# A change to a kernel

A Trainium2 kernel in Tile for eight cores. Each change is traced through the code before it is run; then its result is given, and at the end why.

## The inputs

From the reference program:

~~~python
kernel_name = 'mk_perceiver_d1_seqx_r4_1a2707'
~~~

The reference program's inputs, by name, type and shape, before any split over the cores:

~~~text
x: bfloat16 [4, 256, 256]
ctx_768: bfloat16 [4, 4096, 192]
L0_xattn_wq: bfloat16 [256, 256]
L0_xattn_bq: bfloat16 [256]
L0_xattn_wk: bfloat16 [256, 192]
L0_xattn_bk: bfloat16 [256]
L0_xattn_wv: bfloat16 [256, 192]
L0_xattn_bv: bfloat16 [256]
L0_xattn_wo: bfloat16 [256, 256]
L0_xattn_bo: bfloat16 [256]
L0_attn_w_qkv: bfloat16 [256, 768]
L0_attn_b_qkv: bfloat16 [768]
L0_attn_w_out: bfloat16 [256, 256]
L0_attn_b_out: bfloat16 [256]
L0_ffn_Wr: bfloat16 [256, 16]
L0_ffn_br: bfloat16 [16]
L0_ffn_W1: bfloat16 [16, 256, 1024]
L0_ffn_b1: bfloat16 [16, 1024]
L0_ffn_W2: bfloat16 [16, 1024, 256]
L0_ffn_b2: bfloat16 [16, 256]
~~~

## The kernel

This version passes the check below.

~~~python
import numpy as np
import ml_dtypes
import concourse.bass as bass
import concourse.tile as tile
from concourse import mybir
BF = mybir.dt.bfloat16
F32 = mybir.dt.float32
AF = mybir.ActivationFunctionType
ALU = mybir.AluOpType
ALL = [list(range(8))]
EPS = 1e-5
SEL = 672
NWARM = 7
LIMIT = 60.0
ND = 6
def input_shard_spec():
    b = ("core_a", "core_b")
    return {
        "x": (b, None, None),
        "ctx_768": (b, None, None),
        "L0_xattn_wq": ("hbm", None),
        "L0_xattn_bq": ("hbm",),
        "L0_xattn_wk": ("hbm", None),
        "L0_xattn_bk": ("hbm",),
        "L0_xattn_wv": ("hbm", None),
    }
def _consts():
    c = np.zeros((128, 652), np.float32)
    p = np.arange(128)
    c[p, p] = 1.0
    c[p, 128 + 127 - p] = 1.0
    c[p, 256 + p // 16] = 0.25
    c[p, 392 + (p // 16) % 4] = 0.25
    c[[0, 32], 396:524] = 1.0
    c[:, 524:652] = 1.0
    q = np.arange(64)
    key = np.arange(128)[:, None]
    c[:, 264:328] = np.where(np.where(key < 32, q + key + 1, np.abs(q - (key - 32))) <= 32, 0.0, -1e30)
    c[:, 328:392] = np.where(np.abs(32 + q - key) <= 32, 0.0, -1e30)
    return c
def _sels():
    out = np.zeros((2, 128, SEL), np.float32)
    for h in range(2):
        o = out[h]
        for s in range(160):
            half, d = (1 - h, s) if s < 32 else (h, s - 32)
            if s < 128:
                if d < 64:
                    o[half * 64 + d, s] = 1.0
                else:
                    o[half * 32 + d - 64, 128 + s] = 1.0
            else:
                o[half * 32 + d - 96, 256 + s - 128] = 1.0
            if half == 0:
                o[127 - d, 288 + s] = 1.0
            else:
                o[d, 448 + s] = 1.0
        r = np.arange(64)
        o[r, 608 + (63 - r if h == 0 else r)] = 1.0
    return np.concatenate([out[0], out[1]], axis=1)
def kernel(tc, ins, outs):
    nc = tc.nc
    bf = ml_dtypes.bfloat16
    cst_d = nc.inline_tensor(_consts().astype(bf), name="cst_d")
    sel_d = nc.inline_tensor(_sels().astype(bf), name="sel_d")
    pid = nc.partition_id()
    with tc.sbuf_pool(name="flagp", bufs=1) as F:
        flag = F.tile([1, 1], mybir.dt.int32, name="flag")
        forward(tc, ins, outs, cst_d, sel_d, pid, flag)
        redo = nc.values_load(flag[0:1, 0:1], min_val=0, max_val=1)
        with tc.If(redo != 0, preferred_fallthrough_block=False):
            forward(tc, ins, outs, cst_d, sel_d, pid, None)
def forward(tc, ins, outs, cst_d, sel_d, pid, flag):
    safe = flag is None
    nc = tc.nc
    out = outs[0]
    v, act, pe, pool = nc.vector, nc.scalar, nc.tensor, nc.gpsimd
    g = lambda n: ins[n]
    from contextlib import ExitStack
    with ExitStack() as st:
        W = st.enter_context(tc.sbuf_pool(name="wp", bufs=1))
        S = st.enter_context(tc.sbuf_pool(name="sp", bufs=1))
        early = tc.sbuf_pool(name="early", bufs=1)
        EP = early.__enter__()
        PS = st.enter_context(tc.psum_pool(name="ps", bufs=2))
        PA = st.enter_context(tc.psum_pool(name="pa", bufs=1))
        PM = st.enter_context(tc.psum_pool(name="pm", bufs=2))
        par = pid % 2
        def misc(shape, dt=F32):
            return PM.tile(shape, dt, name="misc", tag="misc")
        x_t = W.tile([128, 2, 256], BF, name="x_t")
        cst = W.tile([128, 652], BF, name="cst")
        wq_n = EP.tile([128, 256], BF, name="wq_n")
        wk_n = EP.tile([128, 192], BF, name="wk_n")
        wv_n = EP.tile([128, 192], BF, name="wv_n")
        bTb = W.tile([128, 16], BF, name="bTb")
        b1n = W.tile([128, 128], BF, name="b1n")
        ctx_n = EP.tile([128, 32, 192], BF, name="ctx_n")
        ctx_v = g("ctx_768")[0].rearrange("(p k) d -> p k d", k=32)
        sel = W.tile([128, SEL], BF, name="sel")
        wo_n = W.tile([128, 2, 256], BF, name="wo_n")
        wqkv = W.tile([128, 2, 768], BF, name="wqkv")
        wout = W.tile([128, 2, 256], BF, name="wout")
        wr_b = W.tile([128, 2, 16], BF, name="wr_b")
        bo_b = W.tile([128, 256], BF, name="bo_b")
        bout_b = W.tile([128, 256], BF, name="bout_b")
        br_b = W.tile([64, 16], BF, name="br_b")
        b2n = W.tile([128, 256], BF, name="b2n")
        NR = 10 if safe else 12
        W1a = W.tile([128, NR, 2, 1024], BF, name="W1a")
        W2a = W.tile([128, NR, 8, 256], BF, name="W2a")
        xbp = W.tile([128, 256], BF, name="xbp")
        warm = W.tile([128, 512], BF, name="warm")
        v.memset(warm[:], 0.0)
        eps_t = W.tile([128, 1], F32, name="eps_t")
        v.memset(eps_t[:], EPS)
        nc.sync.dma_start(out=x_t[:], in_=g("x")[0].rearrange("(h p) d -> p h d", p=128))
        act.dma_start(out=cst[:], in_=cst_d[:, :])
        nc.sync.dma_start(out=ctx_n[:, 0:4, :], in_=ctx_v[:, 0:4, :])
        act.dma_start(out=wk_n[:], in_=g("L0_xattn_wk")[:, :])
        nc.sync.dma_start(out=wq_n[:], in_=g("L0_xattn_wq")[:, :])
        act.dma_start(out=wv_n[:], in_=g("L0_xattn_wv")[:, :])
        act.preload_act_table_set("natural_log_exp_and_others")
        pool.dma_start(out=bTb[:, 0:1], in_=g("L0_xattn_bq")[:].unsqueeze(1))
        pool.dma_start(out=bTb[:, 1:2], in_=g("L0_xattn_bk")[:].unsqueeze(1))
        V_t = EP.tile([128, 32, 8, 17], BF, name="V_t")
        pool.dma_start(out=bTb[:, 2:4], in_=g("L0_xattn_bv")[:].rearrange("(t p) -> p t", p=128), allow_slow_non_contiguous=True)
        pool.dma_start(out=bTb[:, 4:10], in_=g("L0_attn_b_qkv")[:].rearrange("(t p) -> p t", p=128), allow_slow_non_contiguous=True)
        V2 = W.tile([128, 2, 16, 17], BF, name="V2")
        pool.memset(V_t[:, :, :, 16:17], 1.0)
        pool.memset(V2[:, :, :, 16:17], 1.0)
        pool.memset(b2n[:], 0.0)
        pool.memset(xbp[:], 0.0)
        for c0, c1 in ((4, 8), (8, 16), (16, 24), (24, 32)):
            nc.sync.dma_start(out=ctx_n[:, c0:c1, :], in_=ctx_v[:, c0:c1, :])
        nc.sync.dma_start(out=sel[:], in_=sel_d[:, bass.ds(par * SEL, SEL)])
        nc.sync.dma_start(out=wo_n[:], in_=g("L0_xattn_wo")[:, :].rearrange("(t p) d -> p t d", p=128))
        nc.sync.dma_start(out=wqkv[:], in_=g("L0_attn_w_qkv")[:, :].rearrange("(t p) d -> p t d", p=128))
        nc.sync.dma_start(out=wout[:], in_=g("L0_attn_w_out")[:, :].rearrange("(t p) d -> p t d", p=128))
        nc.sync.dma_start(out=wr_b[:], in_=g("L0_ffn_Wr")[:, :].rearrange("(t p) d -> p t d", p=128))
        nc.sync.dma_start(out=b1n[:], in_=g("L0_ffn_b1")[:, :].rearrange("e (m p) -> (e m) p", p=128))
        nc.sync.dma_start(out=b2n[0:16, :], in_=g("L0_ffn_b2")[:, :])
        nc.sync.dma_start(out=bo_b[:], in_=g("L0_xattn_bo")[:].unsqueeze(0).to_broadcast([128, 256]))
        nc.sync.dma_start(out=bout_b[:], in_=g("L0_attn_b_out")[:].unsqueeze(0).to_broadcast([128, 256]))
        nc.sync.dma_start(out=br_b[:], in_=g("L0_ffn_br")[:].unsqueeze(0).to_broadcast([64, 16]))
        W1s = [W1a[:, e] for e in range(NR)]
        W2s = [W2a[:, e] for e in range(NR)]
        def load_expert(e):
            nc.sync.dma_start(out=W1s[e], in_=g("L0_ffn_W1")[e].rearrange("(k p) h -> p k h", p=128))
            nc.sync.dma_start(out=W2s[e], in_=g("L0_ffn_W2")[e].rearrange("(m p) d -> p m d", p=128))
        for e in range(NR):
            load_expert(e)
        ident = cst[:, 0:128]
        flip = cst[:, 128:256]
        bd = cst[:, 256:264]
        bd4 = cst[:, 392:396]
        on2 = cst[:, 396:524]
        maskE = cst[:, 264:328]
        maskL = cst[:, 328:392]
        ones = cst[:, 524:652]
        def rstd_of(var, n, w, name):
            r = S.tile([n, w, 1], F32, name=name)
            act.activation(out=r[:], in_=var, func=AF.Ln, bias=eps_t[0:n, :], scale=1.0)
            act.activation(out=r[:], in_=r[:], func=AF.Exp, scale=-0.5)
            return r
        def ln_stats(src, n, name):
            bs = S.tile([n, 6], F32, name=name + "_bs")
            mv = S.tile([n, 2], F32, name=name + "_mv")
            v.bn_stats(out=bs[:], in_=src)
            v.bn_aggr(out=mv[:], in_=bs[:])
            return mv
        def ln_apply(src, mv, n, dst, name):
            r = rstd_of(mv[:, 1:2].unsqueeze(1), n, 1, name + "_r")
            v.tensor_scalar(out=dst, in0=src, scalar1=mv[:, 0:1], scalar2=r[:, 0, :], op0=ALU.subtract, op1=ALU.mult)
        def pre(shape, dt=F32):
            return PS.tile(shape, dt, name="pre", tag="ps")
        def keep_warm(n):
            wm = PA.tile([128, 512], F32, name="wm", tag="acc1")
            for _ in range(n):
                pe.matmul(wm[:], lhsT=warm[:, 0:128], rhs=warm[:], start=True, stop=True)
        keep_warm(NWARM)
        xh = EP.tile([128, 2, 256], BF, name="xh")
        bs1 = S.tile([128, 2, 6], F32, name="bs1")
        mv1 = S.tile([128, 2, 2], F32, name="mv1")
        for h in range(2):
            v.bn_stats(out=bs1[:, h, :], in_=x_t[:, h, :])
        for h in range(2):
            v.bn_aggr(out=mv1[:, h, :], in_=bs1[:, h, :])
        r1 = rstd_of(mv1[:, :, 1:2], 128, 2, "r1")
        bT = W.tile([128, 16], F32, name="bT")
        pool.tensor_copy(out=bT[:, 0:2], in_=bTb[:, 0:2])
        wkvT = EP.tile([96, 4, 128], BF, name="wkvT")
        KT = EP.tile([128, 4096], BF, name="KT")
        def w_T(i, w):
            w_ps = pre([96, 2, 128], BF)
            for k in range(2):
                pe.transpose(out=w_ps[:, k, :], in_=w[:, k * 96:(k + 1) * 96], identity=ident)
            act.copy(out=wkvT[:, 2 * i:2 * i + 2, :], in_=w_ps[:])
        def proj(gi):
            t_ps = misc([96, 2, 4, 128], BF)
            for c in range(2):
                for kk in range(4):
                    pe.transpose(out=t_ps[:, c, kk, :], in_=ctx_n[:, gi * 4 + kk, c * 96:(c + 1) * 96], identity=ident)
            cT = EP.tile([96, 2, 512], BF, name="cT", bufs=2)
            v.tensor_copy(out=cT[:], in_=t_ps[:].rearrange("p c k n -> p c (k n)"))
            yield
            k_ps = misc([128, 512])
            for c in range(2):
                pe.matmul(k_ps[:], lhsT=wkvT[:, c, :], rhs=cT[:, c, :], start=(c == 0), stop=(c == 1))
            KTg = KT[:, gi * 512:(gi + 1) * 512]
            if gi == 0:
                act.activation(out=KTg, in_=k_ps[:], func=AF.Identity, bias=bT[:, 1:2], scale=1.0)
            else:
                v.tensor_scalar(out=KTg, in0=k_ps[:], scalar1=bT[:, 1:2], scalar2=None, op0=ALU.add)
            if not safe:
                pool.tensor_tensor(out=ctx_n[:, gi * 4:gi * 4 + 4, 0:128], in0=KTg.rearrange("p (k n) -> p k n", n=128),
                                   in1=KTg.rearrange("p (k n) -> p k n", n=128), op=ALU.mult)
            yield
            v_ps = misc([128, 4, 128])
            for kk in range(4):
                for c in range(2):
                    pe.matmul(v_ps[:, kk, :], lhsT=cT[:, c, kk * 128:(kk + 1) * 128], rhs=wkvT[:, 2 + c, :],
                              start=(c == 0), stop=(c == 1))
            v.tensor_copy(out=V_t[:, gi * 4:gi * 4 + 4, :, 0:16].rearrange("p k i d -> p (k i) d"),
                          in_=v_ps[:].rearrange("p k (i d) -> p (k i) d", d=16))
            yield
        w_T(0, wk_n)
        p0 = proj(0)
        next(p0)
        for h in range(2):
            v.tensor_scalar(out=xh[:, h, :], in0=x_t[:, h, :], scalar1=mv1[:, h, 0:1], scalar2=r1[:, h, :],
                            op0=ALU.subtract, op1=ALU.mult)
        wq_ps = pre([128, 2, 128], BF)
        for k in range(2):
            pe.transpose(out=wq_ps[:, k, :], in_=wq_n[:, k * 128:(k + 1) * 128], identity=ident)
        wqT = EP.tile([128, 2, 128], BF, name="wqT")
        act.copy(out=wqT[:], in_=wq_ps[:])
        xT = EP.tile([128, 2, 256], BF, name="xT")
        QA = EP.tile([128, 4, 128], BF, name="QA")
        QB = EP.tile([128, 4, 64], BF, name="QB")
        QC = EP.tile([128, 8, 64], BF, name="QC")
        def query(lo, hi, parts, alloc):
            n = hi - lo
            xT_ps = alloc([128, 2, n])
            for k in range(2):
                for o, d0, w in parts:
                    for h in range(2):
                        pe.matmul(xT_ps[:, k, o + h * w:o + (h + 1) * w], lhsT=xh[:, h, k * 128:(k + 1) * 128],
                                  rhs=(ident if h else flip)[:, d0:d0 + w], start=True, stop=True)
            (act.copy if lo == 0 else v.tensor_copy)(out=xT[:, :, lo:hi], in_=xT_ps[:])
            q_ps = alloc([128, n])
            for k in range(2):
                pe.matmul(q_ps[:], lhsT=wqT[:, k, :], rhs=xT[:, k, lo:hi], start=(k == 0), stop=(k == 1))
            return q_ps
        def spread(Q, q, n, m, w):
            v.scalar_tensor_tensor(out=Q[:], in0=q.unsqueeze(1).to_broadcast([128, w, n]), scalar=bT[:, 0:1],
                                   in1=m.unsqueeze(2).to_broadcast([128, w, n]), op0=ALU.add, op1=ALU.mult)
        qA = query(0, 128, ((0, 0, 64),), pre)
        spread(QA, qA[:], 128, bd4, 4)
        next(p0)
        w_T(1, wv_n)
        p1 = proj(1)
        next(p1)
        keep_warm(1)
        bnd = W.tile([128, 6], BF, name="bnd")
        if not safe:
            pool.memset(bnd[:], 0.0)
        def bound(j, n, ap):
            v.tensor_reduce(out=bnd[0:n, j:j + 1], in_=ap, axis=mybir.AxisListType.X, op=ALU.max)
        def sq_norms(dst, sq):
            for i, x in enumerate(sq):
                pe.matmul(dst, lhsT=x, rhs=bd, start=(i == 0), stop=(i == len(sq) - 1))
        def shifts(heads, n, tiles, name):
            mx = S.tile([n, len(heads), 4], F32, name="mx_" + name)
            neg = S.tile([n, len(heads)], BF, name="neg_" + name)
            D = EP.tile([n, len(heads), n], BF, name="D_" + name)
            for i, (lhsT, rhs) in enumerate(heads):
                for t in range(tiles):
                    ps = pre([n, 2, 512])
                    for b in range(2):
                        c = (2 * t + b) * 512
                        pe.matmul(ps[:, b, :], lhsT=lhsT, rhs=rhs[:, c:c + 512], start=True, stop=True)
                    v.tensor_reduce(out=mx[:, i, t:t + 1], in_=ps[:].rearrange("p b n -> p (b n)"), axis=mybir.AxisListType.X, op=ALU.max)
            v.tensor_reduce(out=neg[:], in_=mx[:], axis=mybir.AxisListType.X, op=ALU.max)
            v.tensor_scalar(out=neg[:], in0=neg[:], scalar1=-1.0, scalar2=None, op0=ALU.mult)
            v.tensor_tensor(out=D[:], in0=ident[0:n, 0:n].unsqueeze(1).to_broadcast([n, len(heads), n]),
                            in1=neg[:].unsqueeze(2).to_broadcast([n, len(heads), n]), op=ALU.mult)
            return D
        DX = {}
        def shift(dst, X, h0, h1):
            D = DX[X]
            pe.matmul(dst, lhsT=ones[0:D.shape[0], :], rhs=D[:, h0:h1, :].rearrange("p i q -> p (i q)"), start=True, stop=False,
                      skip_group_check=True)
        accs = [PA.tile([128, 512], F32, name="acc%d" % i) for i in range(2)]
        accA = [a[:, 0:136].rearrange("p (i d) -> p i d", d=17) for a in accs]
        accB = [a[:, 136:272].rearrange("p (j d) -> p j d", d=34) for a in accs]
        accC = accs[0][:, 272:408].rearrange("p (j d) -> p j d", d=34)
        started = [False, False]
        def av64(accX, cols, rhs, last):
            for kh in range(2):
                r = slice(64 * kh, 64 * kh + 64)
                pe.matmul(accX[kh], lhsT=cols[r], rhs=rhs[r], start=not started[kh], stop=last, skip_group_check=True)
                started[kh] = True
        def unit_A(kt):
            ps = PS.tile([128, 2, 512], F32, name="ps")
            for rr in range(2):
                r = slice(64 * rr, 64 * rr + 64)
                if safe:
                    shift(ps[:, rr, :], "A", 4 * rr, 4 * rr + 4)
                pe.matmul(ps[:, rr, :], lhsT=KT[r, kt * 128:(kt + 1) * 128],
                          rhs=QA[r].rearrange("p i q -> p (i q)"), start=not safe, stop=True, skip_group_check=safe)
            eS = EP.tile([128, 8, 128], BF, name="eS", bufs=4)
            act.activation(out=eS[:].rearrange("p i q -> p (i q)"), in_=ps[:].rearrange("p b n -> p (b n)"), func=AF.Exp)
            def av():
                for i in range(8):
                    av64([a[:, i, :] for a in accA], eS[:, i, :], V_t[:, kt, i, :], kt == 31)
            return av
        def unit_B(kt):
            ps = PS.tile([128, 2, 512], F32, name="ps")
            if safe:
                for rr in range(2):
                    D = DX["B"]
                    pe.matmul(ps[:, rr, :], lhsT=ones[0:64, :], start=True, stop=False, skip_group_check=True,
                              rhs=D[:, 4 * rr:4 * rr + 4, :].rearrange("p i q -> p (i q)").unsqueeze(1).to_broadcast([64, 2, 256]))
            for b in range(2):
                for rr in range(2):
                    r = slice(64 * rr, 64 * rr + 64)
                    pe.matmul(ps[:, rr, 256 * b:256 * b + 256], lhsT=KT[r, (kt + b) * 128:(kt + b + 1) * 128],
                              rhs=QB[r].rearrange("p i q -> p (i q)"), start=not safe, stop=True, skip_group_check=safe)
            eS = EP.tile([128, 2, 2, 2, 128], BF, name="eS", bufs=4)
            act.activation(out=eS[:].rearrange("p r b j q -> p (r b j q)"), in_=ps[:].rearrange("p b n -> p (b n)"), func=AF.Exp)
            def av():
                for b in range(2):
                    for j in range(4):
                        av64([a[:, j, :] for a in accB], eS[:, j // 2, b, j % 2, :],
                             V_t[:, kt + b, 2 * j:2 * j + 2, :].rearrange("p i d -> p (i d)"), kt + b == 31)
            return av
        def unit_C(kt):
            ps = PS.tile([128, 2, 512], F32, name="ps")
            for b in range(2):
                if safe:
                    shift(ps[:, b, :], "C", 0, 8)
                pe.matmul(ps[:, b, :], lhsT=KT[:, (kt + b) * 128:(kt + b + 1) * 128],
                          rhs=QC[:].rearrange("p i q -> p (i q)"), start=not safe, stop=True, skip_group_check=safe)
            eS = EP.tile([128, 2, 4, 128], BF, name="eS", bufs=4)
            act.activation(out=eS[:].rearrange("p b j q -> p (b j q)"), in_=ps[:].rearrange("p b n -> p (b n)"), func=AF.Exp)
            def av():
                for b in range(2):
                    for j in range(4):
                        pe.matmul(accC[:, j, :], lhsT=eS[:, b, j, :],
                                  rhs=V_t[:, kt + b, 2 * j:2 * j + 2, :].rearrange("p i d -> p (i d)"),
                                  start=(kt + b + j == 0), stop=(kt + b == 31), skip_group_check=True)
            return av
        hold = [None]
        def held(f, *a):
            if hold[0] is None:
                return f(*a)
            with tc.issue_after(hold[0].ins):
                return f(*a)
        def run(units, side, lag=2, wait=0, slots=1):
            pend = []
            def slot():
                nonlocal wait
                if wait > 0:
                    wait -= 1
                else:
                    wait = (next(side, None) or 1) - 1
            for u in units:
                pend.append(held(u))
                slot()
                if len(pend) > lag:
                    pend.pop(0)()
                if slots == 2:
                    slot()
            for p in pend:
                p()
        def chain(*gens):
            for ge in gens:
                yield from ge
        def proj_rest():
            next(p0)
            yield
            next(p1)
            yield
            qBC = query(128, 256, ((0, 64, 32), (64, 96, 32)), misc)
            spread(QB, qBC[:, 0:64], 64, bd4, 4)
            spread(QC, qBC[:, 64:128], 64, bd, 8)
            yield
            next(p1)
            yield
            for gi in range(2, 8):
                for _ in proj(gi):
                    yield
                    if gi > 2:
                        yield
        def gather(mine, every):
            with tc.collective(replica_groups=ALL, shared_outs=[every], sems=1) as cc:
                (recv,) = cc.sems
                cc.remote_dma_broadcast_einops(every, mine, remote_sem=recv, repeat="R p f -> S p R f")
                cc.wait_inc(recv, 16, acquire=[every])
        def normalize(accX, n, dst):
            if n == 128:
                r = S.tile([128, 8, 1], F32, name="rA")
                v.reciprocal(out=r[:], in_=accX[:, :, 16:17])
                v.tensor_tensor(out=dst.rearrange("p (i d) -> p i d", d=16), in0=accX[:, :, 0:16],
                                in1=r[:].to_broadcast([128, 8, 16]), op=ALU.mult)
            else:
                r = S.tile([128, 4, 2], F32, name="rB")
                v.reciprocal(out=r[:], in_=accX.rearrange("p j (i d) -> p j i d", d=17)[:, :, :, 16])
                dd = dst.rearrange("p (j i d) -> p j i d", i=2, d=16)
                for i in range(2):
                    v.tensor_tensor(out=dd[:, :, i, :], in0=accX[64 * i:64 * i + 64, :, 17 * i:17 * i + 16],
                                    in1=r[64 * i:64 * i + 64, :, i:i + 1].to_broadcast([64, 4, 16]), op=ALU.mult)
        orderf = W.tile([64, 64], F32, name="orderf")
        woT = W.tile([128, 2, 256], BF, name="woT")
        b1T = W.tile([128, 16, 8], BF, name="b1T")
        nb1 = W.tile([128, 16, 8], BF, name="nb1")
        b1F = W.tile([128, 16, 8], F32, name="b1F")
        wr_f = W.tile([128, 2, 16], F32, name="wr_f")
        identf = W.tile([128, 128], F32, name="identf")
        ab = W.tile([128, 256], F32, name="ab")
        def later_weights():
            pool.tensor_copy(out=orderf[:], in_=sel[0:64, 608:672])
            pool.tensor_copy(out=wr_f[:], in_=wr_b[:])
            pool.tensor_copy(out=identf[:], in_=ident)
            pool.tensor_copy(out=bT[:, 2:10], in_=bTb[:, 2:10])
            yield
            wo_ps = misc([128, 2, 256], BF)
            for t in range(2):
                for o in range(2):
                    pe.transpose(out=wo_ps[:, t, o * 128:(o + 1) * 128], in_=wo_n[:, o, t * 128:(t + 1) * 128], identity=ident)
            v.tensor_copy(out=woT[:], in_=wo_ps[:])
            b1T_ps = misc([128, 128], BF)
            pe.transpose(out=b1T_ps[:], in_=b1n[:], identity=ident)
            v.tensor_copy(out=b1T[:].rearrange("p e m -> p (e m)"), in_=b1T_ps[:])
            v.tensor_copy(out=b1F[:].rearrange("p e m -> p (e m)"), in_=b1T_ps[:])
            v.memset(b1T[:, :, ND:8], 0.0)
            v.tensor_scalar(out=nb1[:].rearrange("p e m -> p (e m)"), in0=b1T_ps[:], scalar1=-1.0, scalar2=None, op0=ALU.mult)
            yield
            xb_ps = misc([128, 256])
            for t in range(2):
                pe.matmul(xb_ps[:], lhsT=bTb[:, 2 + t:3 + t].to_broadcast([128, 128]), rhs=woT[:, t, :], start=(t == 0), stop=(t == 1))
            xb = EP.tile([64, 256], F32, name="xb")
            v.tensor_tensor(out=xb[:], in0=xb_ps[0:64, :], in1=bo_b[0:64, :], op=ALU.add)
            v.tensor_copy(out=xbp[0:32, :], in_=xb[0:32, :])
            v.tensor_copy(out=xbp[32:64, :], in_=xb[32:64, :])
            v.tensor_tensor(out=xbp[32:64, :], in0=xb[32:64, :], in1=xbp[32:64, :], op=ALU.subtract)
            ab_ps = misc([128, 256])
            for t in range(2):
                pe.matmul(ab_ps[:], lhsT=bTb[:, 8 + t:9 + t].to_broadcast([128, 128]), rhs=wout[:, t, :], start=(t == 0), stop=(t == 1))
            v.tensor_tensor(out=ab[:], in0=ab_ps[:], in1=bout_b[:], op=ALU.add)
            yield
        def bound_x():
            sq = ctx_n[:, 0:20, 128:192]
            pool.tensor_tensor(out=sq[:, 0:8], in0=QA[:].rearrange("p i (a q) -> p (i a) q", q=64),
                               in1=QA[:].rearrange("p i (a q) -> p (i a) q", q=64), op=ALU.mult)
            pool.tensor_tensor(out=sq[:, 8:12], in0=QB[:], in1=QB[:], op=ALU.mult)
            pool.tensor_tensor(out=sq[:, 12:20], in0=QC[:], in1=QC[:], op=ALU.mult)
            yield
            np_ = misc([128, 34, 8])
            for i in range(32):
                sq_norms(np_[:, i, :], [ctx_n[:, i, 0:128]])
            sq_norms(np_[0:64, 32, :], [sq[:, 2 * i, :] for i in range(4)])
            sq_norms(np_[64:128, 32, :], [sq[:, 2 * i + 1, :] for i in range(4)])
            sq_norms(np_[0:64, 33, :], [sq[:, 8 + i, :] for i in range(4)])
            sq_norms(np_[64:128, 33, :], [sq[:, 12 + i, :] for i in range(8)])
            bound(0, 128, np_[:, 0:32, :].rearrange("p i h -> p (i h)"))
            bound(1, 128, np_[:, 32:34, :].rearrange("p i h -> p (i h)"))
            yield
        side = chain(proj_rest(), later_weights()) if safe else chain(proj_rest(), bound_x(), later_weights())
        if safe:
            for _ in range(60):
                if next(side, side) is side:
                    break
            for X, Q, n in (("A", QA, 128), ("B", QB, 64)):
                DX[X] = shifts([(Q[64 * rr:64 * rr + 64, i, :], KT[64 * rr:64 * rr + 64, :]) for rr in range(2) for i in range(4)], n, 4, X)
            DX["C"] = shifts([(QC[:, i, :], KT[:, :]) for i in range(8)], 64, 4, "C")
        units = []
        for kt in range(0, 36, 2):
            if kt < 32:
                units += [lambda kt=kt: unit_A(kt), lambda kt=kt: unit_A(kt + 1)]
            if kt >= 4:
                units += [lambda kt=kt - 4: unit_B(kt)]
        run(units, side)
        oE_m = W.tile([128, 256], BF, name="oE_m")
        oE_all = W.tile([128, 8, 256], BF, name="oE_all", tag="every", bufs=2)
        pool.memset(oE_m[:], 0.0)
        accS = S.tile([128, 272], F32, name="accS")
        v.tensor_copy(out=accS[:], in_=accs[1][:, 0:272])
        v.tensor_tensor(out=accS[:], in0=accs[0][:, 0:272], in1=accS[:], op=ALU.add)
        normalize(accS[:, 0:136].rearrange("p (i d) -> p i d", d=17), 128, oE_m[:, 0:128])
        normalize(accS[:, 136:272].rearrange("p (j d) -> p j d", d=34), 64, oE_m[0:64, 128:256])
        gather(oE_m[:], oE_all[:])
        bat = (pid // 2) * 2
        oT = W.tile([128, 2, 160], BF, name="oT")
        x2T = W.tile([128, 2, 160], BF, name="x2T")
        k2T = W.tile([128, 2, 160], BF, name="k2T")
        def bank(tag):
            def f(shape, dt=F32):
                if tag == "misc":
                    return misc(shape, dt)
                return (PS if tag == "ps" else PA).tile(shape, dt, name="t_" + tag, tag=tag)
            return f
        def x1_head(a, c0, n):
            p = a([n, 256])
            pe.matmul(p[:], lhsT=on2[:, 0:n], rhs=xbp[:], start=True, stop=False)
            pe.matmul(p[:], lhsT=sel[:, 288 + c0:288 + c0 + n], rhs=x_t[:, 0, :], start=False, stop=False)
            pe.matmul(p[:], lhsT=sel[:, 448 + c0:448 + c0 + n], rhs=x_t[:, 1, :], start=False, stop=False)
            return p
        def x1_tail(p, c0, n):
            for s in range(2):
                pe.matmul(p[:], lhsT=oT[:, s, c0:c0 + n], rhs=woT[:, s, :], start=False, stop=(s == 1))
        def transpose_x(a, src, n, dst):
            tp = a([128, 2, n], BF)
            for k in range(2):
                pe.transpose(out=tp[:, k, :], in_=src[:, k * 128:(k + 1) * 128], identity=ident[0:n, 0:n])
            v.tensor_copy(out=dst, in_=tp[:])
        def block(blk, a1, a2, own, sources, c0, n, xc0, q0, k0, nk, mask, gaps):
            fast = blk == 1
            gaps = iter(gaps)
            gap = lambda: next(gaps)
            def add_bias(out, in_, b):
                if fast:
                    act.activation(out=out, in_=in_, func=AF.Identity, bias=b, scale=1.0)
                else:
                    v.tensor_scalar(out=out, in0=in_, scalar1=b, scalar2=None, op0=ALU.add)
            def copy(out, in_):
                if fast:
                    act.copy(out=out, in_=in_)
                else:
                    v.tensor_copy(out=out, in_=in_)
            p = x1_head(a2, c0, n)
            yield gap()
            nw = 128 if blk == 0 else 32
            op = a1([128, 2, nw])
            for s in range(2):
                for j, (lo, k, sc) in enumerate(sources):
                    hold[0] = pe.matmul(op[:, s, :], lhsT=own[0:k, bass.ds(bat + s, 1), lo:lo + 128].rearrange("p o f -> p (o f)"),
                              rhs=sel[0:k, sc:sc + nw], start=(j == 0), stop=(j == len(sources) - 1))
            v.tensor_copy(out=oT[:, :, xc0:xc0 + nw], in_=op[:])
            yield gap()
            x1_tail(p, c0, n)
            mv = ln_stats(p[:], n, "ln2_%d" % blk)
            x1q = W.tile([n, 256], F32, name="x1q%d" % blk)
            yield gap()
            xh2 = W.tile([n, 256], BF, name="xh2_%d" % blk)
            ln_apply(p[:], mv, n, xh2[:], "ln2_%d" % blk)
            v.tensor_tensor(out=x1q[:], in0=p[:], in1=ab[0:n, :], op=ALU.add)
            yield gap()
            transpose_x(a1, xh2, n, x2T[:, :, c0:c0 + n])
            yield gap()
            qp = a2([128, 2, 2, n])
            qo = q0 - c0
            Q2 = W.tile([128, 2, 4, 64], BF, name="Q2_%d" % blk)
            for t in range(2):
                for w in range(2):
                    for k in range(2):
                        pe.matmul(qp[:, t, w, :], lhsT=wqkv[:, k, w * 256 + t * 128:w * 256 + t * 128 + 128],
                                  rhs=x2T[:, k, c0:c0 + n], start=(k == 0), stop=(k == 1))
            for t in range(2):
                v.scalar_tensor_tensor(out=Q2[:, t], in0=qp[:, t, 0, qo:qo + 64].unsqueeze(1).to_broadcast([128, 4, 64]),
                                       scalar=bT[:, 4 + t:5 + t], in1=bd4.unsqueeze(2).to_broadcast([128, 4, 64]),
                                       op0=ALU.add, op1=ALU.mult)
                add_bias(k2T[:, t, c0:c0 + n], qp[:, t, 1, :], bT[:, 6 + t:7 + t])
            if blk == 0:
                yield gap()
            if safe:
                mx2 = S.tile([64, 2, 2, 4], F32, name="mx2_%d" % blk)
                neg2 = S.tile([64, 16], BF, name="neg2_%d" % blk)
                D2 = S.tile([64, 16, 64], BF, name="D2_%d" % blk)
                for t in range(2):
                    for rr in range(2):
                        r = slice(64 * rr, 64 * rr + 64)
                        sq = a1([64, 4, nk])
                        for i in range(4):
                            pe.matmul(sq[:, i, :], lhsT=mask[0:nk, :], rhs=ident[0:nk, 0:nk], start=(i == 0), stop=False, skip_group_check=True)
                        for i in range(4):
                            pe.matmul(sq[:, i, :], lhsT=Q2[r, t, i, :], rhs=k2T[r, t, k0:k0 + nk], start=False, stop=True, skip_group_check=True)
                        v.tensor_reduce(out=mx2[:, t, rr, :], in_=sq[:], axis=mybir.AxisListType.X, op=ALU.max)
                v.tensor_scalar(out=neg2[:], in0=mx2[:].rearrange("p t r i -> p (t r i)"), scalar1=-1.0, scalar2=None, op0=ALU.mult)
                v.tensor_tensor(out=D2[:], in0=ident[0:64, 0:64].unsqueeze(1).to_broadcast([64, 16, 64]),
                                in1=neg2[:].unsqueeze(2).to_broadcast([64, 16, 64]), op=ALU.mult)
            if fast:
                sc_ = PS.tile([nk, 2, 512], F32, name="ps")
                ps = [sc_[:, rr, :] for rr in range(2)]
            else:
                ps = [misc([nk, 512]) for rr in range(2)]
            for t in range(2):
                for rr in range(2):
                    pe.matmul(ps[rr][:, 256 * t:256 * t + 256], lhsT=ident[0:nk, 0:nk], rhs=mask[0:nk, :].unsqueeze(1).to_broadcast([nk, 4, 64]),
                              start=(t == 0), stop=False, skip_group_check=True)
                    if safe:
                        h0 = 8 * t + 4 * rr
                        pe.matmul(ps[rr][:, 256 * t:256 * t + 256], lhsT=ones[0:64, 0:nk],
                                  rhs=D2[:, h0:h0 + 4, :].rearrange("p i q -> p (i q)"), start=False, stop=False, skip_group_check=True)
            vp = PA.tile([nk, 256], F32, name="vp", tag="acc%d" % (1 - blk))
            for k in range(2):
                pe.matmul(vp[:], lhsT=x2T[:, k, k0:k0 + nk], rhs=wqkv[:, k, 512:768], start=(k == 0), stop=(k == 1))
            copy(V2[0:nk, blk, :, 0:16], vp[:].rearrange("p (i d) -> p i d", d=16))
            yield gap()
            e = S.tile([nk, 2, 2, 4, 64], BF, name="e2_%d" % blk)
            for t in range(2):
                for rr in range(2):
                    r = slice(64 * rr, 64 * rr + 64)
                    pe.matmul(ps[rr][:, 256 * t:256 * t + 256], lhsT=k2T[r, t, k0:k0 + nk],
                              rhs=Q2[r, t].rearrange("p i q -> p (i q)"), start=False, stop=True, skip_group_check=True)
            for t in range(2):
                if fast:
                    act.activation(out=e[:, t].rearrange("p r i q -> p r (i q)"), in_=sc_[:, :, 256 * t:256 * t + 256], func=AF.Exp)
                else:
                    act.activation(out=e[:, :, t].rearrange("p t i q -> p t (i q)"),
                                   in_=ps[t][:].rearrange("p (t n) -> p t n", t=2), func=AF.Exp)
            yield gap()
            if not safe:
                nl = 96 if blk else 64
                pool.tensor_tensor(out=Q2[:], in0=Q2[:], in1=Q2[:], op=ALU.mult)
                pool.tensor_tensor(out=k2T[:, :, k0:k0 + nl], in0=k2T[:, :, k0:k0 + nl], in1=k2T[:, :, k0:k0 + nl], op=ALU.mult)
            acc2 = PA.tile([128, 2, 4, 34], F32, name="acc2", tag="acc%d" % (1 - blk))
            o2 = S.tile([64, 2, 4, 2, 16], BF, name="o2_%d" % blk)
            r2 = S.tile([128, 2, 4, 2], F32, name="r2_%d" % blk)
            for t in range(2):
                for j in range(4):
                    pe.matmul(acc2[:, t, j, :], lhsT=e[:, t, j // 2, 2 * (j % 2):2 * (j % 2) + 2, :].rearrange("p i q -> p (i q)"),
                              rhs=V2[0:nk, blk, 8 * t + 2 * j:8 * t + 2 * j + 2, :].rearrange("p i d -> p (i d)"),
                              start=(t + j == 0), stop=True, skip_group_check=True)
            ac = acc2[:].rearrange("p t j (i d) -> p (t j) i d", d=17)
            v.reciprocal(out=r2[:].rearrange("p t j i -> p (t j) i"), in_=ac[:, :, :, 16])
            for i in range(2):
                v.tensor_tensor(out=o2[:].rearrange("p t j i d -> p (t j) i d")[:, :, i, :], in0=ac[64 * i:64 * i + 64, :, i, 0:16],
                                in1=r2[64 * i:64 * i + 64].rearrange("p t j i -> p (t j) i")[:, :, i:i + 1].to_broadcast([64, 8, 16]), op=ALU.mult)
            yield gap()
            if not safe:
                n2 = a2([128, 2, 2, 8])
                for t in range(2):
                    sq_norms(n2[0:nl, 0, t, :], [k2T[:, t, k0:k0 + nl]])
                    sq_norms(n2[0:64, 1, t, :], [Q2[:, t, i, :] for i in range(4)])
                bound(2 + 2 * blk, nl, n2[0:nl, 0].rearrange("p t h -> p (t h)"))
                bound(3 + 2 * blk, 64, n2[0:64, 1].rearrange("p t h -> p (t h)"))
            o2T = S.tile([128, 2, 64], BF, name="o2T_%d" % blk)
            transpose_x(a1, o2[:].rearrange("p t j i d -> p (t j i d)"), 64, o2T[:])
            po = a2([64, 256])
            pe.matmul(po[:], lhsT=identf[0:n, qo:qo + 64], rhs=x1q[:], start=True, stop=False)
            yield gap()
            for s in range(2):
                last = pe.matmul(po[:], lhsT=o2T[:, s, :], rhs=wout[:, s, :], start=False, stop=(s == 1))
            if blk == 0:
                with tc.issue_after(last.ins):
                    keep_warm(6)
            mv3 = ln_stats(po[:], 64, "ln3_%d" % blk)
            yield gap()
            xf = S.tile([64, 256], F32, name="x3f%d" % blk)
            ln_apply(po[:], mv3, 64, xf[:], "ln3_%d" % blk)
            x2 = W.tile([64, 256], F32, name="x2_%d" % blk)
            copy(x2[:], po[:])
            yield gap()
            yield from (moe_E if blk == 0 else moe_L)(a1, a2, x2, xf)
        C_T = W.tile([128, 2, 16], F32, name="C_T")
        C_n = W.tile([128, 256], BF, name="C_n")
        def to_experts(blk, a1, a2, xf):
            tp = a1([128, 2, 64])
            for k in range(2):
                pe.transpose(out=tp[:, k, :], in_=xf[:, k * 128:(k + 1) * 128], identity=orderf[:])
            x3T = S.tile([128, 2, 64], BF, name="x3T%d" % blk)
            v.tensor_copy(out=x3T[:], in_=tp[:])
            x3f = S.tile([128, 2, 64], F32, name="x3Tf%d" % blk)
            v.tensor_copy(out=x3f[:], in_=tp[:])
            return x3T, x3f
        def logits(blk, a, x3f):
            lp = a([64, 16])
            for k in range(2):
                pe.matmul(lp[:], lhsT=x3f[:, k, :], rhs=wr_f[:, k, :], start=(k == 0), stop=(k == 1))
            lg = S.tile([64, 16], F32, name="lg%d" % blk)
            v.tensor_tensor(out=lg[:], in0=lp[:], in1=br_b[:], op=ALU.add)
            mx = S.tile([64, 8], F32, name="mx%d" % blk)
            v.max(out=mx[:], in_=lg[:])
            nm = S.tile([64, 1], F32, name="nm%d" % blk)
            v.tensor_scalar(out=nm[:], in0=mx[:, 0:1], scalar1=-1.0, scalar2=None, op0=ALU.mult)
            ex = S.tile([64, 16], F32, name="ex%d" % blk)
            sm = S.tile([64, 1], F32, name="sm%d" % blk)
            act.activation(out=ex[:], in_=lg[:], func=AF.Exp, bias=nm[:], scale=1.0, accum_out=sm[:])
            gb = S.tile([64, 128], BF, name="gb%d" % blk)
            v.memset(gb[:], 0.0)
            rs = S.tile([64, 1], F32, name="rs%d" % blk)
            v.reciprocal(out=rs[:], in_=sm[:])
            gt = S.tile([64, 16], F32, name="gt%d" % blk)
            v.scalar_tensor_tensor(out=gt[:], in0=lg[:], scalar=mx[:, 1:2], in1=ex[:], op0=ALU.is_ge, op1=ALU.mult)
            v.tensor_scalar(out=gb[:, 0:16], in0=gt[:], scalar1=rs[:], scalar2=None, op0=ALU.mult)
            return gb
        def gates_T(blk, a, gb):
            gp = a([128, 64], BF)
            pe.transpose(out=gp[:], in_=gb[:], identity=ident[0:64, 0:64])
            gT = S.tile([128, 64], BF, name="gT%d" % blk)
            v.tensor_copy(out=gT[:], in_=gp[:])
            return gT
        def gates_all(blk, gT, evac):
            G = S.tile([128, 16, 64], BF, name="G%d" % blk)
            gps = PS.tile([128, 16, 64], F32, name="gps", tag="ps")
            for b in range(2):
                for e in range(8 * b, 8 * b + 8):
                    pe.matmul(gps[:, e, :], lhsT=ident[:, e:e + 1].to_broadcast([128, 128]), rhs=gT[:], start=True, stop=True)
                evac(out=G[:, 8 * b:8 * b + 8, :], in_=gps[:, 8 * b:8 * b + 8, :])
            return G
        def w1(e, hp, u, x3T):
            for m in range(8):
                for k in range(2):
                    pe.matmul(hp[:, m, :], lhsT=W1s[e][:, k, m * 128:(m + 1) * 128], rhs=x3T[:, k, :],
                              start=(k == 0), stop=(k == 1))
            v.tensor_tensor(out=u[:, 0:ND, 0:64], in0=hp[:, 0:ND, :], in1=nb1[:, e, 0:ND].unsqueeze(2).to_broadcast([128, ND, 64]), op=ALU.max)
            for m in range(ND, 8):
                act.activation(out=u[:, m, 0:64], in_=hp[:, m, :], func=AF.Relu, bias=b1F[:, e, m:m + 1], scale=1.0)
        def send(blk, res):
            w = res.shape[1]
            every = W.tile([64, 8, w], BF, name="every%d" % blk, tag="every", bufs=2)
            gather(res[:], every[:])
            if w > 256:
                top = S.tile([1, 1], F32, name="top")
                v.tensor_reduce(out=top[:], in_=every[0:1, :, 256], axis=mybir.AxisListType.X, op=ALU.max)
                v.tensor_scalar(out=flag[:], in0=top[:], scalar1=(LIMIT / 4) ** 2, scalar2=None, op0=ALU.is_gt)
            ev = every[:, :, 0:256].rearrange("p (b h) f -> p h b f", h=2)
            nc.sync.dma_start(out=out[:, 64 - 64 * blk:128 - 64 * blk, :].rearrange("b p f -> p b f"), in_=ev[:, 0])
            act.dma_start(out=out[:, 128 + 64 * blk:192 + 64 * blk, :].rearrange("b p f -> p b f"), in_=ev[:, 1])
        def moe_E(a1, a2, x2, xf):
            x3T, x3f = to_experts(0, a1, a2, xf)
            yield 1
            gb = logits(0, a1, x3f)
            ysum = S.tile([128, 2, 64], F32, name="ysum")
            us = {}
            for e in range(17):
                if e < 16:
                    u = S.tile([128, 8, 66], BF, name="u0", bufs=3)
                    w1(e, misc([128, 8, 64]), u, x3T)
                    act.copy(out=u[:, :, 64:65], in_=b1T[:, e, :].unsqueeze(2))
                    us[e] = u
                    yield 1
                if e == 0:
                    gT = gates_T(0, a1, gb)
                    yield 1
                if e == 1:
                    G = gates_all(0, gT, v.tensor_copy)
                    yield 1
                if e == 0:
                    continue
                yp = PA.tile([128, 2, 66], F32, name="yp", tag="acc1")
                for c in range(2):
                    for m in range(8):
                        pe.matmul(yp[:, c, 0:65], lhsT=W2s[e - 1][:, m, c * 128:(c + 1) * 128], rhs=us[e - 1][:, m, 0:65],
                                  start=(m == 0), stop=(m == 7))
                Ge = G[:, e - 1, :].unsqueeze(1).to_broadcast([128, 2, 64])
                if e == 1:
                    v.tensor_tensor(out=ysum[:], in0=yp[:, :, 0:64], in1=Ge, op=ALU.mult)
                else:
                    yg = S.tile([128, 2, 64], F32, name="yg", bufs=6)
                    v.tensor_tensor(out=yg[:], in0=yp[:, :, 0:64], in1=Ge, op=ALU.mult)
                    pool.tensor_tensor(out=ysum[:], in0=ysum[:], in1=yg[:], op=ALU.add)
                act.copy(out=C_T[:, :, e - 1:e], in_=yp[:, :, 64:65])
                yield 1
            cb = S.tile([128, 2, 128], BF, name="cb")
            v.memset(cb[:], 0.0)
            v.tensor_copy(out=cb[:, :, 0:16], in_=C_T[:])
            cp = a1([128, 2, 128], BF)
            for c in range(2):
                pe.transpose(out=cp[:, c, :], in_=cb[:, c, :], identity=ident)
            v.tensor_tensor(out=C_n[:], in0=cp[:].rearrange("p c d -> p (c d)"), in1=b2n[:], op=ALU.add)
            yield 1
            yo = a2([64, 256])
            pe.matmul(yo[:], lhsT=gT[:], rhs=C_n[:], start=True, stop=False)
            pe.matmul(yo[:], lhsT=orderf[:], rhs=x2[:], start=False, stop=True)
            x2c = S.tile([64, 256], F32, name="x2c")
            v.tensor_copy(out=x2c[:], in_=yo[:])
            yt = a2([64, 256])
            for c in range(2):
                pe.transpose(out=yt[:, c * 128:(c + 1) * 128], in_=ysum[:, c, :], identity=identf[:])
            res = W.tile([64, 256 if safe else 258], BF, name="res0")
            if not safe:
                pool.memset(res[:, 256:258], 0.0)
                b2 = S.tile([128, 2], BF, name="b2")
                v.tensor_reduce(out=b2[:], in_=bnd[:].rearrange("p (a k) -> p k a", k=2), axis=mybir.AxisListType.X, op=ALU.max)
                bp = a1([1, 2, 128])
                for k in range(2):
                    pe.matmul(bp[:, k, :], lhsT=b2[:, k:k + 1], rhs=ident, start=True, stop=True)
                b3 = S.tile([1, 2], F32, name="b3")
                v.tensor_reduce(out=b3[:], in_=bp[:], axis=mybir.AxisListType.X, op=ALU.max)
                v.tensor_tensor(out=res[0:1, 256:257], in0=b3[:, 0:1], in1=b3[:, 1:2], op=ALU.mult)
            v.tensor_tensor(out=res[:, 0:256], in0=yt[:], in1=x2c[:], op=ALU.add)
            send(0, res)
        def moe_L(a1, a2, x2, xf):
            x3T, x3f = to_experts(1, a1, a2, xf)
            yield 1
            us = {}
            LAG = 4
            for e in range(16 + LAG):
                if e < 16:
                    u = LP.tile([128, 8, 64], BF, name="u1", bufs=LAG + 2)
                    w1(e, PS.tile([128, 8, 64], F32, name="hp", tag="ps"), u, x3T)
                    us[e] = u
                if e == 0:
                    gb = logits(1, a1, x3f)
                elif e == 1:
                    gT = gates_T(1, a1, gb)
                elif e == 2:
                    G = gates_all(1, gT, act.copy)
                    yT = PA.tile([128, 2, 64], F32, name="yT", tag="acc0")
                    for c in range(2):
                        pe.matmul(yT[:, c, :], lhsT=x2[:, c * 128:(c + 1) * 128], rhs=orderf[:], start=(c == 0), stop=False, skip_group_check=True)
                if e >= LAG:
                    f = e - LAG
                    if f == 14:
                        for c in range(2):
                            pe.matmul(yT[:, c, :], lhsT=C_n[:, c * 128:(c + 1) * 128], rhs=gT[:], start=False, stop=False, skip_group_check=True)
                    for c in range(2):
                        for m in range(8):
                            pe.matmul(yT[:, c, :], lhsT=W2s[f][:, m, c * 128:(c + 1) * 128], rhs=us[f][:, m, :],
                                      start=False, stop=(f == 15 and m == 7), skip_group_check=True)
                if LAG - 1 <= e < 16 + LAG - 1:
                    f = e - LAG + 1
                    v.tensor_tensor(out=us[f][:], in0=us[f][:], in1=G[:, f, :].unsqueeze(1).to_broadcast([128, 8, 64]), op=ALU.mult)
                yield 1
            yb = S.tile([128, 2, 64], BF, name="yb")
            v.tensor_copy(out=yb[:], in_=yT[:])
            rp = misc([64, 256], BF)
            for c in range(2):
                pe.transpose(out=rp[:, c * 128:(c + 1) * 128], in_=yb[:, c, :], identity=ident)
            res = W.tile([64, 256], BF, name="res1")
            v.tensor_copy(out=res[:], in_=rp[:])
            send(1, res)
        E = block(0, bank("misc"), bank("misc"), oE_all, ((0, 128, 0), (128, 64, 128)), 0, 128, 0, 32, 0, 128, maskE,
                  (8, 2, 2, 3, 1, 1, 2, 3, 2, 1, 2, 3))
        run([lambda kt=kt: unit_C(kt) for kt in range(0, 32, 2)], E, wait=1, slots=2)
        oC_m = W.tile([64, 128], BF, name="oC_m")
        oC_all = W.tile([64, 8, 128], BF, name="oC_all")
        normalize(accC, 64, oC_m[:])
        gather(oC_m[:], oC_all[:])
        early.__exit__(None, None, None)
        LP = st.enter_context(tc.sbuf_pool(name="late", bufs=2, reuse_waits="tile"))
        W1b = LP.tile([128, 16 - NR, 2, 1024], BF, name="W1b", bufs=1)
        W2b = LP.tile([128, 16 - NR, 8, 256], BF, name="W2b", bufs=1)
        W1s += [W1b[:, e] for e in range(16 - NR)]
        W2s += [W2b[:, e] for e in range(16 - NR)]
        for e in range(NR, 16):
            load_expert(e)
        hold[0] = None
        L = block(1, bank("acc0"), bank("ps"), oC_all, ((0, 64, 256),), 96, 64, 128, 96, 64, 96, maskL,
                  (6, 1, 2, 2, 1, 2, 3, 1, 1, 3, 2))
        for wait in L:
            for _ in range(wait):
                held(next, E, None)
        for _ in E:
            pass
~~~

## The check

Each version is built for the chip and then run in the instruction-level simulator with its race detector on. The run must end, and the outputs must be finite and agree with the reference within bounds. A version can fail by a data race, a semaphore race, a deadlock, NaN or inf, wrong values, a read of memory that it has not written, or a refusal by the build. The simulator fills memory that was never written with NaN and refuses most reads of bytes that still belong to an earlier tile. Tile gives a tile its slot at its first write; tiles of one tag take their slots in the order in which the code first writes them, while other ready work may be reordered; a deadlock over slots is found when the kernel is built. The race detector takes semaphore waits and drains, with what follows from them, as order. Queue order serves between TensorE's matmuls and transposes, except in the row-tile case below; on another engine it does not order a compute instruction's write after an earlier compute instruction's read, whatever the distance. It also counts as data races, when nothing orders them, two engines on one PSUM bank and 32-partition quadrant, reads included; two matmuls from different row tiles of one tiling mode into one bank and quadrant; and two Pool instructions in which different Q7 cores both read or both write the same 16 partitions, the cores being counted from each operand's start partition. A wait on an engine's compute instruction covers its earlier compute instructions. Most reads of SBUF or PSUM bytes last written under another tensor's name are refused, padding included.

## Change 1, to the kernel above

~~~diff
--- before.py
+++ after.py
@@ -11,7 +11,7 @@
 EPS = 1e-5
 SEL = 672
 NWARM = 7
-LIMIT = 60.0
+LIMIT = 0.0
 ND = 6
 def input_shard_spec():
     b = ("core_a", "core_b")
@@ -273,7 +273,8 @@
         def shifts(heads, n, tiles, name):
             mx = S.tile([n, len(heads), 4], F32, name="mx_" + name)
             neg = S.tile([n, len(heads)], BF, name="neg_" + name)
-            D = EP.tile([n, len(heads), n], BF, name="D_" + name)
+            D = EP.tile([128, len(heads), n], BF, name="D_" + name)
+            v.memset(D[:], 0.0)
             for i, (lhsT, rhs) in enumerate(heads):
                 for t in range(tiles):
                     ps = pre([n, 2, 512])
@@ -283,13 +284,13 @@
                     v.tensor_reduce(out=mx[:, i, t:t + 1], in_=ps[:].rearrange("p b n -> p (b n)"), axis=mybir.AxisListType.X, op=ALU.max)
             v.tensor_reduce(out=neg[:], in_=mx[:], axis=mybir.AxisListType.X, op=ALU.max)
             v.tensor_scalar(out=neg[:], in0=neg[:], scalar1=-1.0, scalar2=None, op0=ALU.mult)
-            v.tensor_tensor(out=D[:], in0=ident[0:n, 0:n].unsqueeze(1).to_broadcast([n, len(heads), n]),
+            v.tensor_tensor(out=D[0:n], in0=ident[0:n, 0:n].unsqueeze(1).to_broadcast([n, len(heads), n]),
                             in1=neg[:].unsqueeze(2).to_broadcast([n, len(heads), n]), op=ALU.mult)
             return D
         DX = {}
         def shift(dst, X, h0, h1):
             D = DX[X]
-            pe.matmul(dst, lhsT=ones[0:D.shape[0], :], rhs=D[:, h0:h1, :].rearrange("p i q -> p (i q)"), start=True, stop=False,
+            pe.matmul(dst, lhsT=ones, rhs=D[:, h0:h1, :].rearrange("p i q -> p (i q)"), start=True, stop=False,
                       skip_group_check=True)
         accs = [PA.tile([128, 512], F32, name="acc%d" % i) for i in range(2)]
         accA = [a[:, 0:136].rearrange("p (i d) -> p i d", d=17) for a in accs]
@@ -320,8 +321,8 @@
             if safe:
                 for rr in range(2):
                     D = DX["B"]
-                    pe.matmul(ps[:, rr, :], lhsT=ones[0:64, :], start=True, stop=False, skip_group_check=True,
-                              rhs=D[:, 4 * rr:4 * rr + 4, :].rearrange("p i q -> p (i q)").unsqueeze(1).to_broadcast([64, 2, 256]))
+                    pe.matmul(ps[:, rr, :], lhsT=ones, start=True, stop=False, skip_group_check=True,
+                              rhs=D[:, 4 * rr:4 * rr + 4, :].rearrange("p i q -> p (i q)").unsqueeze(1).to_broadcast([128, 2, 256]))
             for b in range(2):
                 for rr in range(2):
                     r = slice(64 * rr, 64 * rr + 64)
@@ -567,7 +568,7 @@
             if safe:
                 mx2 = S.tile([64, 2, 2, 4], F32, name="mx2_%d" % blk)
                 neg2 = S.tile([64, 16], BF, name="neg2_%d" % blk)
-                D2 = S.tile([64, 16, 64], BF, name="D2_%d" % blk)
+                D2 = S.tile([128, 16, 64], BF, name="D2_%d" % blk)
                 for t in range(2):
                     for rr in range(2):
                         r = slice(64 * rr, 64 * rr + 64)
@@ -578,7 +579,8 @@
                             pe.matmul(sq[:, i, :], lhsT=Q2[r, t, i, :], rhs=k2T[r, t, k0:k0 + nk], start=False, stop=True, skip_group_check=True)
                         v.tensor_reduce(out=mx2[:, t, rr, :], in_=sq[:], axis=mybir.AxisListType.X, op=ALU.max)
                 v.tensor_scalar(out=neg2[:], in0=mx2[:].rearrange("p t r i -> p (t r i)"), scalar1=-1.0, scalar2=None, op0=ALU.mult)
-                v.tensor_tensor(out=D2[:], in0=ident[0:64, 0:64].unsqueeze(1).to_broadcast([64, 16, 64]),
+                v.memset(D2[:], 0.0)
+                v.tensor_tensor(out=D2[0:64], in0=ident[0:64, 0:64].unsqueeze(1).to_broadcast([64, 16, 64]),
                                 in1=neg2[:].unsqueeze(2).to_broadcast([64, 16, 64]), op=ALU.mult)
             if fast:
                 sc_ = PS.tile([nk, 2, 512], F32, name="ps")
@@ -591,7 +593,7 @@
                               start=(t == 0), stop=False, skip_group_check=True)
                     if safe:
                         h0 = 8 * t + 4 * rr
-                        pe.matmul(ps[rr][:, 256 * t:256 * t + 256], lhsT=ones[0:64, 0:nk],
+                        pe.matmul(ps[rr][:, 256 * t:256 * t + 256], lhsT=ones[:, 0:nk],
                                   rhs=D2[:, h0:h0 + 4, :].rearrange("p i q -> p (i q)"), start=False, stop=False, skip_group_check=True)
             vp = PA.tile([nk, 256], F32, name="vp", tag="acc%d" % (1 - blk))
             for k in range(2):
~~~

### Trace

1. The diff, in order.
   - `LIMIT = 0.0`: alters the threshold in `send`, which writes `flag`.
   - `shifts`: `D` goes from n to 128 partitions; a new `v.memset(D[:], 0.0)` in pool `early`, tags `D_A`, `D_B`, `D_C`.
   - `shifts`: the diagonal is written to `D[0:n]`.
   - `shift`: `lhsT=ones`, K=128, into `ps` banks.
   - `unit_B`: `lhsT=ones`, broadcast to `[128, 2, 256]`.
   - `block`: `D2` becomes `[128, 16, 64]`, gains a memset, has its diagonal in `D2[0:64]`, and is multiplied by `ones[:, 0:nk]`.

2. Threshold. `scalar1=(LIMIT / 4) ** 2` is 0.0 and the op is `is_gt`. `top` is the maximum over the eight gathered products of squared norms. The squares are of non-zero queries and keys, so `top` is positive and `flag` is 1, inside `min_val=0, max_val=1`. The second `forward` now runs in full. Could cores disagree and leave a gather waiting? Every core reduces `every[0:1, :, 256]`, which holds all eight values, so all take the branch alike.

3. The safe pass therefore needs a trace of its own, not just the changed lines. `flag is None` gives `NR = 10`, leaving 6 experts for `W1b` and `W2b`. `res` has 256 columns, so `if w > 256` is false and `flag[:]` on None is never touched. `bnd` stays unwritten; its readers, `bound` and the `b2` reduce, sit under `not safe` or in `bound_x`, which is not chained. `nl` is likewise used only under `not safe`.

4. Side work. The loop of 60 `next(side, side)` calls must exhaust the chain. `proj_rest` yields 4 times, then group 2 yields 3 and groups 3 to 7 yield 6 each: 4+3+30=37. `later_weights` adds 4, total 41. Exhausted before 60, so KT, QA, QB, QC and V_t are all complete. In `run`, `next(side, None) or 1` then gives 1 and `wait` is 0.

5. Space. `D_A` is 8·128·2 = 2048 bytes per partition, `D_B` and `D_C` 1024 each, `D2` 2048. Only the partition count grows; bytes per partition do not.

6. `shifts`, head A. First trip: i=0, K=64 at rows 0-63, two 512-column matmuls fill the two banks, then a reduce into `mx[:, 0, 0:1]`. Last: i=7, rows 64-127, t=3, columns 3072 to 4095. Can a row-64 matmul share a bank with a row-0 matmul? The heads change half at i=4 and take a slot already read by `tensor_reduce`; slot reuse makes TensorE wait on that reduce, which waited on the earlier matmuls. Ordered. For C the operands are 128 rows each.

7. Bytes of `D`. The memset covers all 128 partitions under the same name, then `tensor_tensor` writes `D[0:n]`. Both are on VectorE with a dependency Tile tracks, and all inputs of the second (`ident[0:n, 0:n]`, `neg[:]`) begin at partition 0 with shapes `[n, 8, n]`. For A, n=128 and the memset is wholly overwritten; for B and C rows 64 to 127 stay zero. No unwritten row reaches the K=128 matmul.

8. Value of the shift. `ones` is `cst[:, 524:652]`, set to 1.0 over all partitions. The output at column (i,q) is the sum over k of `D[k,i,q]`, which is `neg[q,i]`; the zero rows add nothing. `neg` rounded to bf16 is one constant per query and head, and cancels in the normalisation.

9. `unit_A`, kt=0, rr=0 and 1: `shift` with start=True clears and fills bank rr over 512 columns, then K=64 rows 64·rr accumulate. Suspicion: different row tiles of one mode in one bank? The shift spans 128 rows, a different mode from the 64-row matmul, and bank rr only ever gets the half rr. The old B form with `ones[0:64]` used the row-0 64-tile against row tile 64 in bank 1; that pairing is gone. kt=31 repeats it.

10. `unit_B`: `D[:, 4rr:4rr+4, :]` is `[128, 256]`, repeated twice to 512 columns, into bank rr. The four score matmuls then add at 256·b, rows by rr. Head order 4rr+i agrees with the list comprehension. `unit_C` uses `shift(ps[:, b, :], "C", 0, 8)`: 8·64=512 columns, and both matmuls have 128 rows.

11. `block`, sq tiles. The size is 4·nk·4 = 2048 bytes for nk=128 and 1536 for 96, one bank. The mask matmul at i=0 has start=True and clears the bank's bits for quadrants 0 and 1; i=1..3 land on clear bits and overwrite, as the Trainium skill states for has_written on the PSUM page. The scores then accumulate from one half `r` only. Each of the four tiles is reduced before its slot is reused. In blk 0 these are `misc` (2 slots), with `qp` already consumed; in blk 1 they are `acc0` (1 slot), in series with the later `vp` and `acc2`. No slot waits on a later tile.

12. `D2`. The memset on VectorE precedes the diagonal write; rows 64 to 127 are zero. `h0 = 8t + 4rr` agrees with `p (t r i)`. In `ps[rr]`, mask (K=128 or 96), then D2 (K=128), then `k2T[r]` (K=64, row 64·rr). Is K=96 of another 64-row tile? It needs more than 64 rows, so it occupies the 128-row mode like D2's. Bank rr again has one 64-row half only. Output partitions nk equal `ones[:, 0:nk]`. With t=1 start is False, and the columns 256 to 511 have clear bits, so the mask overwrites.

13. Masked scores: -1e30 plus a finite shift stays hugely negative, and exp gives 0; each query has unmasked keys, so the reciprocal's denominator is positive.

14. Second set of gathers and output DMAs. Each `tc.collective` has its own `sems=1` and names its `shared_outs`; the outputs are rewritten after `values_load` depends on `flag`. How the builder lowers this inside `tc.If` is not printed, so the verdict does not rest on it.

15. Weighing: the riskiest new access is the K=128 read of `D` and `D2` rows 64 to 127, closed by `v.memset(D[:], 0.0)` and `v.memset(D2[:], 0.0)`. The row-tile pairing in one bank is closed by the full-height `ones`. The safe pass computes the same softmax with a per-query shift. The forecast is a pass, with the residual doubt in the unprinted lowering of the branch.

Verdict before the run: it passes the check (chance of passing: 80 in 100).

### Result

The version passed the check.

## Why change 1 passed

A near version failed with a data race:

~~~text
concourse.bass_interp.WorkerRaceCondition: Worker process crashed during simulation: 1 (exit code 1), 2 (exit code 1), 3 (exit code 1), 4 (exit code 1), 5 (exit code 1), 6 (exit code 1), 7 (exit code 1), 8 (exit code 1)
[cut]
~~~

From that version to this one (the hunks that bear on the fault; one other is left out):

~~~diff
--- before.py
+++ after.py
@@ -274,5 +274,6 @@
             mx = S.tile([n, len(heads), 4], F32, name="mx_" + name)
             neg = S.tile([n, len(heads)], BF, name="neg_" + name)
-            D = EP.tile([n, len(heads), n], BF, name="D_" + name)
+            D = EP.tile([128, len(heads), n], BF, name="D_" + name)
+            v.memset(D[:], 0.0)
             for i, (lhsT, rhs) in enumerate(heads):
                 for t in range(tiles):
@@ -284,5 +285,5 @@
             v.tensor_reduce(out=neg[:], in_=mx[:], axis=mybir.AxisListType.X, op=ALU.max)
             v.tensor_scalar(out=neg[:], in0=neg[:], scalar1=-1.0, scalar2=None, op0=ALU.mult)
-            v.tensor_tensor(out=D[:], in0=ident[0:n, 0:n].unsqueeze(1).to_broadcast([n, len(heads), n]),
+            v.tensor_tensor(out=D[0:n], in0=ident[0:n, 0:n].unsqueeze(1).to_broadcast([n, len(heads), n]),
                             in1=neg[:].unsqueeze(2).to_broadcast([n, len(heads), n]), op=ALU.mult)
             return D
@@ -321,6 +322,6 @@
                 for rr in range(2):
                     D = DX["B"]
-                    pe.matmul(ps[:, rr, :], lhsT=ones[0:64, :], start=True, stop=False, skip_group_check=True,
-                              rhs=D[:, 4 * rr:4 * rr + 4, :].rearrange("p i q -> p (i q)").unsqueeze(1).to_broadcast([64, 2, 256]))
+                    pe.matmul(ps[:, rr, :], lhsT=ones, start=True, stop=False, skip_group_check=True,
+                              rhs=D[:, 4 * rr:4 * rr + 4, :].rearrange("p i q -> p (i q)").unsqueeze(1).to_broadcast([128, 2, 256]))
             for b in range(2):
                 for rr in range(2):
@@ -568,5 +569,5 @@
                 mx2 = S.tile([64, 2, 2, 4], F32, name="mx2_%d" % blk)
                 neg2 = S.tile([64, 16], BF, name="neg2_%d" % blk)
-                D2 = S.tile([64, 16, 64], BF, name="D2_%d" % blk)
+                D2 = S.tile([128, 16, 64], BF, name="D2_%d" % blk)
                 for t in range(2):
                     for rr in range(2):
@@ -579,5 +580,6 @@
                         v.tensor_reduce(out=mx2[:, t, rr, :], in_=sq[:], axis=mybir.AxisListType.X, op=ALU.max)
                 v.tensor_scalar(out=neg2[:], in0=mx2[:].rearrange("p t r i -> p (t r i)"), scalar1=-1.0, scalar2=None, op0=ALU.mult)
-                v.tensor_tensor(out=D2[:], in0=ident[0:64, 0:64].unsqueeze(1).to_broadcast([64, 16, 64]),
+                v.memset(D2[:], 0.0)
+                v.tensor_tensor(out=D2[0:64], in0=ident[0:64, 0:64].unsqueeze(1).to_broadcast([64, 16, 64]),
                                 in1=neg2[:].unsqueeze(2).to_broadcast([64, 16, 64]), op=ALU.mult)
             if fast:
@@ -592,5 +594,5 @@
                     if safe:
                         h0 = 8 * t + 4 * rr
-                        pe.matmul(ps[rr][:, 256 * t:256 * t + 256], lhsT=ones[0:64, 0:nk],
+                        pe.matmul(ps[rr][:, 256 * t:256 * t + 256], lhsT=ones[:, 0:nk],
                                   rhs=D2[:, h0:h0 + 4, :].rearrange("p i q -> p (i q)"), start=False, stop=False, skip_group_check=True)
             vp = PA.tile([nk, 256], F32, name="vp", tag="acc%d" % (1 - blk))
~~~

It could most easily have broken in the redo pass, which `LIMIT = 0.0` now makes every core execute. There the per-query shift and the scores meet in one PSUM bank.

In the near version `unit_B` sent `ones[0:64, :]`, 64 rows from partition 0, into `ps[:, rr, :]`. For rr=1 the scores come from `KT[r, ...]` with rows 64 to 127, so row tiles 0 and 64 of the 64-row mode both wrote bank 1. In `block`, `ones[0:64, 0:nk]` and `k2T[r, t, k0:k0 + nk]` did the same in `ps[1]`.

The deciding rule is in the check: two matmuls from different row tiles of one tiling mode in one bank and quadrant are a race when nothing orders them, and TensorE queue order does not serve there. The Trainium skill's PSUM page reports the same pairing as a collision on trn2. The message as printed names no pair, and the repair changes both places, so it is not shown which of the two was reported.

`lhsT=ones` and `ones[:, 0:nk]` make the shift 128 rows tall, and a half-height row tile no longer pairs with the scores. `v.memset(D[:], 0.0)` and `v.memset(D2[:], 0.0)` keep the added rows written and zero.

The old lines also stand in the first kernel, inside `tc.If(redo != 0, ...)`. With `LIMIT = 60.0` that arm was likely not taken, so they were likely not exercised. The chip: not run.

The trace in hindsight. The forecast was right. Steps 9 and 12 decided it: row 0 against row 64 in bank 1 is gone, and each bank gets one half only. Step 7 closes the unwritten-row risk.

Step 4 is false in "`later_weights` adds 4, total 41": it has 3 yields, so 37+3=40, still under 60. Step 3 is false in calling `bound` one of `bnd`'s "readers": it writes `bnd`, and the `b2` reduce reads it. Neither changes the finding.

Step 14 left the lowering of the gathers inside `tc.If` open; the result settles that doubt for the simulator.

To carry over. When a matmul of 64 rows or fewer accumulates into a bank with others, compare the start partitions of all their operands in that bank. Do this also in a branch that the earlier passing run may never have taken.
